# A change to a kernel

A Trainium2 kernel in raw Bass. Each change is traced through the code before it is run; then its result is given, and at the end why.

## The inputs

From the reference program:

~~~python
kernel_name = 'mk_conv_seq_d4_conv_nhwc512_r4_7338f1'
~~~

The reference program's inputs, by name, type and shape:

~~~text
x: float32 [8, 32, 32, 128]
L0_conv_gn_scale: float32 [128]
L0_conv_gn_bias: float32 [128]
L0_conv_w_qkv: float32 [128, 384]
L0_conv_w_out: float32 [128, 128]
L0_conv_b_out: float32 [128]
L1_conv_t: float32 [8]
L1_conv_gn_scale: float32 [128]
L1_conv_gn_bias: float32 [128]
L1_conv_w_qkv: float32 [128, 384]
L1_conv_b_qkv: float32 [384]
L1_conv_w_out: float32 [128, 128]
L1_conv_b_out: float32 [128]
L2_conv_ln_g: float32 [128]
L2_conv_ln_b: float32 [128]
L2_conv_Wq: float32 [128, 128]
L2_conv_bq: float32 [128]
L2_conv_Wk: float32 [128, 128]
L2_conv_bk: float32 [128]
L2_conv_Wv: float32 [128, 128]
L2_conv_bv: float32 [128]
L2_conv_Wp: float32 [128, 128]
L2_conv_bp: float32 [128]
L3_conv_gamma: float32 [128]
L3_conv_beta: float32 [128]
L3_conv_wq: float32 [128, 128]
L3_conv_bq: float32 [128]
L3_conv_wk: float32 [128, 128]
L3_conv_bk: float32 [128]
L3_conv_wv: float32 [128, 128]
L3_conv_bv: float32 [128]
L3_conv_wp: float32 [128, 128]
L3_conv_bp: float32 [128]
~~~

## The kernel

This version passes the check below. Parts that the changes do not touch are left out, as marked.

~~~python
from contextlib import ExitStack
import numpy as np
import concourse.bass as bass
from concourse import mybir
P = 128
IMAGES, TOKENS, CHANNELS = 8, 1024, 128
HEADS, HD = 8, 16
GROUP = 4
KT = TOKENS // P
HALF = TOKENS // 2
QT = KT // 2
LAYERS_WITH_HEADS = 2
HEAD_STAGES = [(0, 0), (0, 1)] + [s for i in range(IMAGES - 2) for s in ((1, i), (0, i + 2))] + [(1, 6), (1, 7)]
FULL_STAGES = [(2, 0), (2, 1)] + [s for i in range(IMAGES - 2) for s in ((3, i), (2, i + 2))] + [(3, 6), (3, 7)]
FULLS_AFTER = {4: 1, 6: 2, 8: 2, 10: 2, 12: 2, 14: 2, 15: 5}
ROUNDS_OF_STAGE = 4
# ... lines 17 to 19 left out
TILES = GROUP * KT
# ... lines 21 to 30 left out
PARTS = 2
PARTS_RING = 3
STACK = HD * len(Q_PART)
SHIFT = 2
SHIFTS = 2 * SHIFT
ROWS = P // 2
HEAD_PAIRS = HEADS // 2
STACK_COLUMNS = 2 * HEAD_PAIRS * TOKENS
F32, F32R = mybir.dt.float32, mybir.dt.float32r
ALU = mybir.AluOpType
ACT = mybir.ActivationFunctionType
AX_X = mybir.AxisListType.X
GN_STEPS, LN_STEPS = 9, 8
NO_BANK = ("stats", "apply", "lnstats0", "lnstats1", "lnapply0", "lnapply1")
SMALL = ("gn1", "gn2")
# ... lines 46 to 51 stand in the diff
NORM_FAST = ("stats", "gn1", "gn2", "apply")
def half_of(name):
    return int(name[-1]) if name[-1] in "01" else 0
def kind_of(name):
    return name if name in ("gn1", "gn2") else name.rstrip("01")
class Banks:
    def __init__(self):
        self.holders, self.last, self.count = [None] * BANKS, [-1] * BANKS, 0
    def take(self, choices, holder):
        chosen = min(choices, key=lambda banks: max(self.last[b] for b in banks))
        before = []
        for b in chosen:
            if self.holders[b] is not None and self.holders[b] not in before:
                before.append(self.holders[b])
            self.holders[b], self.last[b] = holder, self.count
        self.count += 1
# ... lines 68 to 77 left out
        if plan.in_pairs(item) and item[1] not in HALVES:
# ... lines 79 to 83 left out
class Plan:
# ... lines 85 to 105 left out
        self.order = self.first()
# ... lines 107 to 144 left out
    def place_chunks(self):
# ... lines 146 to 150 left out
        last = IMAGES - 1
        for i in range(IMAGES):
# ... lines 153 to 189 left out
            up = ["up", *NORM]
# ... lines 191 to 197 left out
    def place_tiles(self):
# ... lines 199 to 208 left out
        for b, (kind, _) in enumerate(self.beats):
            chunk = any(c[0] == "chunk" and c[1] in HALVES for c in self.extra.get(b, []))
# ... lines 211 to 221 left out
        done, at = [float(self.FIRST_TILES)], 0
        while at < ends:
            low, high, low_at, high_at, to = -1.0, 1e9, at, at, at
            while to < ends and low <= high:
                to += 1
                span = time[to] - time[at]
                if (least[to] - done[at]) / span >= low:
                    if (least[to] - done[at]) / span > high:
                        to, slope = high_at, high
                        break
                    low, low_at = (least[to] - done[at]) / span, to
                if (most[to] - done[at]) / span <= high:
                    if (most[to] - done[at]) / span < low:
                        to, slope = low_at, low
                        break
                    high, high_at = (most[to] - done[at]) / span, to
            else:
                to, slope = low_at, low
            done += [done[at] + slope * (time[b] - time[at]) for b in range(at + 1, to + 1)]
            at = to
        counts = [int(d + 1e-6) for d in done]
        at = {b: tiles[counts[b]:counts[b + 1]] for b in range(ends)}
        at[-1] = tiles[:self.FIRST_TILES]
        return at
    STACK_SLOTS = 11
    FULL_BEAT_WEIGHT = 1.1
# ... lines 248 to 264 stand in the diff
        for n in ("k0", "k1", "q0", "v0", "v1"):
            order.append(("chunk", n, 0, 1))
            order += tiles[at:at + 4]
            at += 4
            if n in SPLIT:
                order.append(("write", 1, SPLIT.index(n)))
        return order + tiles[at:]
    def tiles_of(self, b):
        groups = []
        for r, n in self.tiles.get(b, []):
            groups.append([("tile", r, n)])
            if n == 3 and r > 0 and ("shift", r - 1) not in self.shifted:
                groups[-1].append(("shift", r - 1))
                self.shifted.add(groups[-1][-1])
# ... lines 279 to 287 left out
    def beat(self, b):
        kind, n = self.beats[b]
        groups, extra = self.tiles_of(b), list(self.extra.get(b, []))
        kinds = [self.beats[a][0] if 0 <= a < len(self.beats) else None for a in range(b - 2, b + 3)]
        def take(count):
            taken = sum(groups[:count], [])
            del groups[:count]
            return taken
        if kind == "head":
# ... lines 297 to 299 left out
            pairs = [("pair", 2 * n), ("pair", 2 * n + 1)] if own else []
# ... lines 301 to 310 left out
            chunk = any(c[0] == "chunk" and c[1] not in NO_BANK for c in extra)
# ... lines 312 to 344 left out
        order = [] if kinds[1] == "head" else [("turn", n)]
# ... lines 346 to 372 left out
    def count(self):
        self.banks, self.before, banks, part = {}, {}, Banks(), "head"
        self.use, self.takes, self.chunks = {}, {}, []
        self.gn, self.ln, self.roots, self.tile_nth = {}, {}, {}, {}
# ... lines 377 to 380 left out
        self.parts_sent, sent = {}, [0] * PARTS_RING
        self.tmp_before, tmp_held = {}, None
        self.rows_first, self.split = {}, {}
# ... lines 384 to 390 left out
        for c, after in zip(on_tensor, on_tensor[1:]):
# ... lines 392 to 394 left out
        for item in self.order:
            kind = item[0]
            if kind == "tile":
                self.tile_nth[item] = len(self.tile_nth)
                rows = item[2] % 2
            if kind == "pair":
                self.rows_first[item] = 1 - rows
            part = part_of(item, part)
            if self.in_work(item) or self.in_pairs(item):
                taken = banks.take_for(self, item, part)
# ... lines 405 to 426 left out
        for b, (kind, n) in enumerate(self.beats):
# ... lines 428 to 434 left out
        for b, (kind, n) in enumerate(self.beats):
# ... lines 436 to 453 left out
        for item in self.order:
            use = None
            if item[0] == "load" and item[1] != 1:
                use = ("load", item[1])
            elif item[0] == "chunk" and item[1] == "lnapply0":
                use = ("ln", item[3])
            elif item[0] == "chunk" and item[1] == "up" and item[2] == 3:
                use = ("up", item[3])
            if use:
                self.tmp_before[use], tmp_held = tmp_held, use
    def taker(self, item):
        return "act" if item[0] == "chunk" and kind_of(item[1]) in TAKEN_BY_ACT else "dve"
def attention_blocks(nc, x, weights, vectors, averages, out):
    plan = Plan()
    with ExitStack() as ctx:
        def sb(name, shape, dt=F32):
            return ctx.enter_context(nc.sbuf_tensor(name, shape, dt))
        def psum(name, shape, dt=F32):
            return ctx.enter_context(nc.psum_tensor(name, shape, dt))
        def sem(name):
            return ctx.enter_context(nc.semaphore(name))
        w = sb("w", [P, weights.shape[1]])
        vec = sb("vec", [P, vectors.shape[1]])
        qbias = sb("qbias", [P, 4])
        obias = sb("obias", [P, 2])
# ... lines 479 to 484 stand in the diff
        h = sb("h", [P, TOKENS])
        x2tok = sb("x2tok", [P, KT, CHANNELS])
        y2 = sb("y2", [P, 2, KT, CHANNELS])
        q_full = sb("q_full", [P, 2, PARTS, TOKENS], F32R)
        k_full = sb("k_full", [P, 2, PARTS, TOKENS], F32R)
        v_full = sb("v_full", [P, 2, KT, CHANNELS])
        parts = sb("parts", [P, PARTS_RING, PARTS, HALF], F32R)
        q_stack = sb("q_stack", [P, STACK_COLUMNS], F32R)
        k_stack = sb("k_stack", [P, STACK_COLUMNS], F32R)
        v_heads = sb("v_heads", [P, 2, KT, HEADS * (HD + 1) + HD - 1])
        probs = sb("probs", [P, PROB_RING, GROUP, HALF])
# ... lines 496 to 502 left out
        stats = sb("stats", [P, KT, nc.vector.BN_STATS_DIM])
# ... lines 504 to 509 left out
        gscale = sb("gscale", [P, 1])
        gshift = sb("gshift", [P, 2])
# ... lines 512 to 514 left out
        qs = q_stack[:, :].rearrange("p (i a h t) -> p i a h t", i=2, a=2, h=HEAD_PAIRS)
# ... lines 516 to 526 left out
        def w_out(layer, g=0):
# ... lines 528 to 531 left out
        banks = psum("banks", [P, BANKS, HALF])
        outs = psum("outs", [P, HALF])
        k_scratch = nc.dram_tensor("k_scratch", [PARTS, HD, HEADS, 2, HALF], F32, kind="Internal").ap()
        q_scratch = nc.dram_tensor("q_scratch", [PARTS, HD, 2, HEADS, HALF], F32, kind="Internal").ap()
# ... lines 536 to 540 left out
        ones_ready = [sem("ones0_ready"), sem("ones1_ready")]
        zeros_ready = [sem("zeros0_ready"), sem("zeros1_ready")]
# ... lines 543 to 550 left out
        bank_full = sem("bank_full")
        taken_by = {n: sem(f"taken_by_{n}") for n in ("act", "dve")}
        gn_step = sem("gn_step")
        ln_step = sem("ln_step")
        rstd_ready = sem("rstd_ready")
        h_ready = sem("h_ready")
        skip_ready = sem("skip_ready")
        upper_ready = sem("upper_ready")
        lower_ready = sem("lower_ready")
# ... lines 560 to 565 stand in the diff
        shift_hi = sem("shift_hi")
        shift_in = [sem("shift0_in"), sem("shift1_in")]
        pair_full = sem("pair_full")
        exp_done = sem("exp_done")
        pv_done = sem("pv_done")
# ... lines 571 to 583 left out
        def taken(*chunk):
            item = chunk if chunk[0] == "shift" else ("chunk", *chunk)
            return taken_by[plan.taker(item)], plan.takes[item] + 1
        def bank_of(item):
            first, last = plan.banks[item][0], plan.banks[item][-1]
            if first == last:
                return banks[:, first, :]
            return banks[:, first:last + 1, :].rearrange("p a k -> p (a k)")
# ... lines 592 to 594 left out
        def tiles_of(half):
            return slice(QT * half, QT * (half + 1))
        def columns_of(half):
            return slice(HALF * half, HALF * (half + 1))
        def stack_half(i):
            return slice(STACK_COLUMNS // 2 * i, STACK_COLUMNS // 2 * (i + 1))
        def heads_of(r):
            return GROUP // 2 * (r // 2 % 2), r % 2, r // ROUNDS_OF_STAGE % 2
        def h_of(layer, i):
            return h1[:, i % 2, :] if layer == 1 else h[:, :]
        def normed_of(layer, i):
            return tmp_columns if layer == 3 else x0[:, i % 2, :]
        def loaded_image(i):
            return y2[:, 1, :, :] if i == 1 else tmp[:, :, :]
        def image_at(tensor, i):
            return tensor[i].rearrange("(p j) c -> p j c", j=KT)
# ... lines 611 to 617 stand in the diff
                both = to[:, plan.full_index[layer, i] % 2, :, columns_of(half_of(name))]
            return both[:, 0, :], both[:, 1, :]
        def bias_of(name, layer):
            return qbias[:, layer:layer + 1] if name[0] == "q" else vec_of(layer, 3)
        def split_done(name, layer, i):
            return lower_ready, plan.split[name, layer, i] + 1
        def y_done(layer, i, pairs_of_tiles):
            return f_y, QT * plan.full_index[layer, i] + pairs_of_tiles
        def tmp_free(use):
            before = plan.tmp_before[use]
            if before is None:
                return None
            if before[0] == "load":
                return taken("in", 0, before[1])
            if before[0] == "ln":
                return taken("back", 2, before[1])
            return h_ready, plan.gn[3, before[1]] + 1
# ... lines 635 to 644 stand in the diff
            return split_done(*before)
        with nc.Block() as block:
            @block.sync
            def _(sp):
                def load(i):
                    if i >= 2:
                        sp.wait_ge(*tmp_free(("load", i)))
                    sp.dma_start(loaded_image(i), image_at(x, i)).then_inc(image_loaded[i % 2], 16)
                def write(g, c):
                    n, half, at = SPLIT[c][0], half_of(SPLIT[c]), slot_of(SPLIT[c], *HEAD_STAGES[g])
                    sp.wait_ge(*split_done(SPLIT[c], *HEAD_STAGES[g]))
# ... lines 656 to 669 stand in the diff
                    for c in range(first, first + 2):
# ... lines 671 to 676 stand in the diff
                        for first, count in ((both, PARTS * HD), (again, HD)):
                            part = slice(ROWS * half + first, ROWS * half + first + count)
                            if n == "k":
                                rows = ks[part, g % 2, :, some, :].rearrange("r a m t -> r m (a t)")
                                heads = k_scratch.rearrange("b r (m h) a t -> h (b r) m (a t)", h=2)
                                heads = heads[half, 0:count, some, :]
                            else:
                                rows = qs[part, g % 2, at, :, :]
                                heads = q_scratch.rearrange("b r a (m h) t -> h a (b r) m t", h=2)[half, at, 0:count]
                            sp.dma_start(rows.bitcast(F32), heads).then_inc(stacked[piece], 16)
                def shift(r):
                    first, a, i = heads_of(r)
                    sp.wait_ge(*taken("shift", r))
                    for half in range(2):
                        for j in range(SHIFT):
                            at = ROWS * (half + 1) - SHIFT + j
                            row = qs[at:at + 1, i, a, first:first + GROUP // 2, :]
                            part = shift_parts[TILES // 4 * half:TILES // 4 * (half + 1), j, :]
                            sp.dma_start(row.rearrange("o h (n q) -> o (h n) q", n=QT).bitcast(F32),
                                         part.bitcast(F32)).then_inc(shift_in[r % 2], 16)
                def store(m):
# ... lines 698 to 702 left out
                    sp.wait_ge(f_y, m + 1)
                    sp.dma_start(image_at(out, i)[:, tiles, :], y2[:, i % 2, tiles, :]
                                 ).then_inc(y_stored[i % 2], 16)
                for item in plan.order:
# ... lines 707 to 709 left out
                    elif kind == "constants":
                        sp.dma_start(avg[:, :], averages).then_inc(averages_loaded, 16)
                        sp.dma_start(vec[:, :], vectors).then_inc(vectors_loaded, 16)
                        sp.dma_start(w[:, :], weights).then_inc(weights_loaded, 16)
                    elif kind == "merge":
                        sp.wait_ge(weights_loaded, 16)
                        columns = slice(12 * P, 16 * P)
                        for n in range(GROUP):
                            rows = slice(2 * HD * n, 2 * HD * n + HD)
                            to = w[2 * HD * n + HD:2 * HD * (n + 1), columns].rearrange("r (l g c) -> r l g c", l=2, g=2)
                            both = weights[rows, columns].rearrange("r (l g c) -> r l g c", l=2, g=2)
                            sp.dma_start(to[:, :, 0, :], both[:, :, 1, :]).then_inc(weights_merged, 16)
# ... lines 722 to 729 left out
                sp.wait_ge(y_stored[0], 16 * 2 * IMAGES // 2)
                sp.wait_ge(y_stored[1], 16 * (2 * (IMAGES // 2 - 1) + QT))
            @block.gpsimd
            def _(pool):
                def inverse_root(layer, i):
# ... lines 735 to 737 left out
                    else:
                        pool.wait_ge(*taken("gn2", layer, i))
                    nc.gpsimd.tensor_tensor(rstd[:, 0:n], var_eps[:, 0:n], minus_half[:, 0:n],
                                            ALU.pow).then_inc(rstd_ready, 1)
                def deviation(layer, i):
                    step0 = GN_STEPS * plan.gn[layer, i]
                    pool.wait_ge(*taken("gn1", layer, i))
                    nc.gpsimd.tensor_tensor(dev[:, :], mv[:, 0, 0:1], gmean[:, :], ALU.subtract
                                            ).then_inc(gn_step, 1)
                    pool.wait_ge(gn_step, step0 + 4)
                    nc.gpsimd.tensor_tensor(dev[:, :], dev[:, :], dev[:, :], ALU.mult).then_inc(gn_step, 1)
                    pool.wait_ge(gn_step, step0 + 5)
                    nc.gpsimd.tensor_tensor(var_in[:, :], dev[:, :], mv[:, 0, 1:2], ALU.add).then_inc(gn_step, 1)
                def scale_and_shift(layer, i):
                    step0 = GN_STEPS * plan.gn[layer, i]
                    pool.wait_ge(rstd_ready, plan.roots[layer, i] + 1)
                    if plan.gn[layer, i] > 0:
                        pool.wait_ge(h_ready, plan.gn[layer, i])
                    nc.gpsimd.tensor_tensor(gscale[:, :], rstd[:, 0:1], vec_of(layer, 0), ALU.mult
                                            ).then_inc(gn_step, 1)
                    pool.wait_ge(gn_step, step0 + 7)
                    nc.gpsimd.tensor_tensor(gshift[:, 0:1], gmean[:, :], gscale[:, :], ALU.mult
                                            ).then_inc(gn_step, 1)
                    pool.wait_ge(gn_step, step0 + 8)
                    nc.gpsimd.tensor_tensor(gshift[:, 1:2], vec_of(layer, 1), gshift[:, 0:1], ALU.subtract
# ... lines 763 to 770 stand in the diff
                    if r >= ROUNDS_OF_STAGE:
                        pool.wait_ge(o_ready, 2 * (r // ROUNDS_OF_STAGE - 1) + half + 1)
                    inv = o_inv[:, :].unsqueeze(2).to_broadcast([P, HALF // 32, HD])
                    nc.gpsimd.tensor_tensor(o_both[:, half, :, HD * g:HD * (g + 1)], o_turn[:, :, 0:HD], inv,
                                            ALU.mult).then_inc(o_scaled, 1)
                def add_bias(layer, i):
                    if layer == 2:
                        pool.wait_ge(ln_step, LN_STEPS * (plan.ln[layer, i] + 1))
                        to = x2tok[:, :, :]
                    else:
                        pool.wait_ge(*taken("up", 3, i))
                        to = y2[:, i % 2, :, :]
                    if plan.full_index[layer, i] == 0:
                        pool.wait_ge(biases_ready, 1)
                    bias = obias_row[:, layer - 2, :].unsqueeze(1).to_broadcast([P, KT, CHANNELS])
                    nc.gpsimd.tensor_tensor(to, to, bias, ALU.add).then_inc(skip_ready, 1)
# ... lines 787 to 792 stand in the diff
                    nc.gpsimd.tensor_tensor(lower, raw_of(name, layer, i), upper.bitcast(F32), ALU.subtract
                                            ).then_inc(lower_ready, 1)
                def fill_ones(i):
                    for rows in (slice(ROWS // 2, ROWS), slice(ROWS + ROWS // 2, P)):
                        nc.gpsimd.memset(k_stack[rows, stack_half(i)].bitcast(F32), 1.0).then_inc(ones_ready[i], 1)
                fill_ones(0)
                pool.wait_ge(ones_ready[0], 2)
                for item in plan.order:
# ... lines 801 to 803 left out
                    if kind != "chunk":
                        continue
                    name, layer, i = item[1:]
                    if name == "gn1":
                        deviation(layer, i)
                    elif name in ("gn2", "lnstats1"):
                        inverse_root(layer, i)
                        if name == "gn2":
# ... lines 812 to 818 stand in the diff
                            fill_ones(1)
                            pool.wait_ge(ones_ready[1], 2)
                    elif name == "lnapply1" or name == "up" and layer == 3:
# ... lines 822 to 827 stand in the diff
                    if kind not in TAKEN_BY_ACT:
                        return
                    bank = bank_of(item)
                    by_token = bank.rearrange("p (j c) -> p j c", c=CHANNELS)
# ... lines 832 to 837 stand in the diff
                        last = nc.scalar.copy(x2tok[:, :, :], by_token)
                    elif kind == "up":
                        if tmp_free(("up", i)):
                            act.wait_ge(*tmp_free(("up", i)))
                        last = nc.scalar.copy(tmp_columns, bank)
                    elif kind == "back":
                        last = nc.scalar.activation(h[:, :], bank, ACT.Identity,
                                                    bias=vec_of(layer, 1), scale=vec_of(layer, 0))
                    elif kind == "v" and layer < LAYERS_WITH_HEADS:
                        to = v_heads[:, plan.head_index[layer, i] % 2, tiles_of(half), 0:HEADS * (HD + 1)]
                        to = to.rearrange("p j (h d) -> p j h d", h=HEADS)[:, :, :, 0:HD]
                        last = nc.scalar.copy(to, by_token.rearrange("p j (h d) -> p j h d", h=HEADS))
                    elif kind == "v":
                        last = nc.scalar.copy(v_full[:, plan.full_index[layer, i] % 2, tiles_of(half), :], by_token)
# ... lines 852 to 858 left out
                    last.then_inc(taken_by["act"], 1)
                def shift(r):
                    act.wait_ge(bank_full, plan.use["shift", r] + 1)
# ... lines 862 to 885 left out
                def full_exp(n):
                    act.wait_ge(f_max, n + 1)
                    probs_free(("f_exp", n))
                    nc.scalar.activation(p_full[:, n % 2, :], bank_of(("scores", n)), ACT.Exp,
                                         bias=neg_max1[:, n % SUMS:n % SUMS + 1],
                                         accum_out=sum1[:, n % SUMS:n % SUMS + 1]).then_inc(f_exp, 1)
                def full_copy(n):
                    act.wait_ge(f_turned, n + 1)
                    m = n // 2
                    if n % 2 == 0:
                        probs_free(("turn", m))
                    nc.scalar.copy(pT_full[m % 2][:, :, P * (n % 2):P * (n % 2 + 1)],
# ... lines 898 to 903 stand in the diff
                        chunk(item)
                    elif kind == "shift":
                        shift(item[1])
                    elif kind == "pair":
# ... lines 908 to 913 left out
            def _(dve):
                def chunk(item):
                    _, name, layer, i = item
                    kind, half = kind_of(name), half_of(name)
                    if (layer, i) in plan.gn:
                        step0 = GN_STEPS * plan.gn[layer, i]
# ... lines 920 to 930 stand in the diff
                    elif kind == "gn1":
                        dve.wait_ge(bank_full, plan.use[item] + 1)
                        nc.vector.tensor_copy(gmean[:, :], bank_of(item)[:, 0:1]).then_inc(taken_by["dve"], 1)
                    elif kind == "gn2":
# ... lines 935 to 944 stand in the diff
                            dve.wait_ge(gn_step, GN_STEPS * (plan.norms_before[layer, i] - 1) + 6)
                        for j in range(QT * half, QT * (half + 1)):
                            last = nc.vector.bn_stats(stats[:, j, :], x2tok[:, j, :])
                        last.then_inc(ln_step, 1)
                        dve.wait_ge(ln_step, ln_step0 + 3 * half + 1)
                        for j in range(QT * half, QT * (half + 1)):
                            last = nc.vector.bn_aggr(mv[:, j, :], stats[:, j, :])
                        last.then_inc(ln_step, 1)
                        dve.wait_ge(ln_step, ln_step0 + 3 * half + 2)
                        nc.vector.tensor_scalar(var_eps[:, tiles_of(half)], mv[:, tiles_of(half), 1],
                                                LN_EPS, None, ALU.add).then_inc(ln_step, 1)
                    elif kind == "lnapply":
# ... lines 957 to 960 left out
                        for j in range(QT * half, QT * (half + 1)):
                            last = nc.vector.tensor_scalar(tmp[:, j, :], x2tok[:, j, :], mv[:, j, 0:1],
                                                           rstd[:, j:j + 1], ALU.subtract, ALU.mult)
                        last.then_inc(ln_step, 1)
                    elif kind == "out":
                        x_of = x0 if layer == 0 else h1
                        dve.wait_ge(bank_full, plan.use[item] + 1)
                        if (layer, i, half) == (0, 0, 0):
                            dve.wait_ge(biases_ready, 1)
# ... lines 970 to 978 stand in the diff
                                            shift_parts[:, 0, :].bitcast(F32), ALU.subtract
                                            ).then_inc(taken_by["dve"], 1)
                def tile_maximum(r, n):
                    t = plan.tile_nth["tile", r, n]
                    dve.wait_ge(tile_full, t + 1)
                    column = TILES // 2 * (n % 2) + n // 2
                    nc.vector.tensor_reduce(part_max[:, r % 2, column:column + 1], bank_of(("tile", r, n)),
# ... lines 986 to 991 left out
                def turn_outputs(r):
# ... lines 993 to 998 left out
                    nc.vector.reciprocal(o_inv[:, :], o_turn[:, :, HD]).then_inc(o_inverse, 1)
                def turn_back(r):
                    dve.wait_ge(o_scaled, r + 1)
                    if r > ROUNDS_OF_STAGE:
# ... lines 1003 to 1005 left out
                        dve.wait_ge(bank_full, plan.use["chunk", *last_out] + 1)
                    elif r % 2:
                        dve.wait_ge(bank_full, plan.use["chunk", "out0", *HEAD_STAGES[0]] + 1)
                    nc.vector.transpose(oT[:, :],
                                        o_both[:, r % 2, :, :].rearrange("p b c -> p (b c)")).then_inc(o_ready, 1)
                def full_max(n):
                    dve.wait_ge(f_scores, n + 1)
                    nc.vector.tensor_reduce(neg_max1[:, n % SUMS:n % SUMS + 1],
                                            bank_of(("scores", n)), AX_X, ALU.max, negate=True).then_inc(f_max, 1)
# ... lines 1015 to 1018 left out
                def full_output(m):
# ... lines 1020 to 1022 left out
                    if m % QT == 0:
# ... lines 1024 to 1026 left out
                    for j in range(2):
                        n = 2 * m + j
                        t = n % KT
                        skip = x2tok[:, t, :] if layer == 2 else y2[:, i % 2, t, :]
                        last = nc.vector.scalar_tensor_tensor(
                            y2[:, i % 2, t, :], outs[:, P * j:P * (j + 1)],
# ... lines 1033 to 1039 stand in the diff
                    nc.vector.tensor_scalar(qbias[:, layer:layer + 1], vec_of(layer, 2), scale, None, ALU.mult
                                            ).then_inc(qbias_ready, 1)
                for item in plan.order:
                    kind = item[0]
                    if kind == "chunk":
                        chunk(item)
                    elif kind == "biases":
                        nc.vector.memset(v_heads[:, :, :, HD:HEADS * (HD + 1):HD + 1], 1.0)
                        nc.vector.memset(v_heads[:, :, :, HEADS * (HD + 1):], 1.0)
                        dve.wait_ge(weights_loaded, 16)
                        for layer in (2, 3):
                            nc.vector.tensor_scalar(w_of(layer, 0), w_of(layer, 0), FULL_SCALE, None, ALU.mult
# ... lines 1052 to 1081 left out
            def _(pe):
                def wait_for_banks(item, k=0):
                    for before in plan.before[item][k]:
# ... lines 1085 to 1092 left out
                        elif before[0] == "shift":
                            pe.wait_ge(*taken(*before))
                        else:
                            pe.wait_ge(*taken(*before[1:]))
# ... lines 1097 to 1100 left out
                def product(item, to, weights, moving):
                    if item not in plan.by_columns:
                        return nc.tensor.matmul(to, weights, moving, start=True, stop=True)
                    for n in range(P // 32):
                        some = slice(32 * n, 32 * (n + 1))
                        last = nc.tensor.matmul(to[some, :], weights[:, some], moving, start=True, stop=True)
                    return last
                def chunk(item):
# ... lines 1109 to 1112 left out
                    bank = bank_of(item)
# ... lines 1114 to 1117 left out
                    elif kind == "up" and layer == 2:
                        pe.wait_ge(*taken("out1", 1, i))
                        last = turn(bank, range(KT), lambda j: h1[:, i % 2, P * j:P * (j + 1)])
                    elif kind == "up":
                        pe.wait_ge(*y_done(2, i, QT))
                        last = turn(bank, range(KT), lambda j: y2[:, i % 2, j, :])
                    elif kind == "back":
                        pe.wait_ge(ln_step, LN_STEPS * (plan.ln[layer, i] + 1))
                        last = turn(bank, range(KT), lambda j: tmp[:, j, :])
                    elif kind == "gn1":
                        pe.wait_ge(gn_step, GN_STEPS * plan.gn[layer, i] + 3)
                        last = product(item, bank[:, 0:1], group_avg[layer], mv[:, 0, 0:1])
                    elif kind == "gn2":
                        pe.wait_ge(gn_step, GN_STEPS * plan.gn[layer, i] + 6)
                        last = product(item, bank[:, 0:1], group_avg[layer], var_in[:, :])
                    elif kind in ("q", "k", "v"):
# ... lines 1134 to 1140 stand in the diff
                            if (layer, i) == (2, 0):
                                pe.wait_ge(products_kept, 2)
                            for j in range(QT):
                                t = QT * half + j
                                last = product(item, bank[:, P * j:P * (j + 1)],
                                               h_of(layer, i)[:, P * t:P * (t + 1)], w_of(layer, 2))
                        else:
                            if (name, layer, i) == ("q0", 2, 0):
                                pe.wait_ge(scaled_ready, 2)
                            last = product(item, bank, w_of(layer, "qk".index(kind)),
                                           h_of(layer, i)[:, columns_of(half)])
                    elif kind == "out":
                        pe.wait_ge(weights_merged, 16 * GROUP)
                        pe.wait_ge(o_ready, 2 * plan.head_index[layer, i] + half + 1)
                        last = product(item, bank, w_out(layer), oT[:, :])
                    last.then_inc(bank_full, 1)
                def shift(r):
                    wait_for_banks(("shift", r))
                    pe.wait_ge(max_ready, r + 1)
                    to = bank_of(("shift", r))[0:TILES // 2, 0:P]
                    if ("shift", r) in plan.by_columns:
                        last = nc.tensor.matmul(to, neg_max[:, r % 2, :], ident, start=True, stop=True)
                    else:
                        last = nc.tensor.transpose(to, neg_max[:, r % 2, :], ident)
                    last.then_inc(bank_full, 1)
                def score_tile(r, n):
                    first, a, i = heads_of(r)
                    heads, t, keys, half = first + n // (2 * KT), n // 4 % QT, n // 2 % 2, n % 2
# ... lines 1169 to 1175 stand in the diff
                def pair(t):
                    u, n = t // 2, t % 2
                    r, key = u // KT, u % KT
                    first, a, i = heads_of(r)
                    if key == 0 and n == 0:
                        pe.wait_ge(shift_in[r % 2], 16 * SHIFTS * (r // 2 + 1))
                    for k, half in enumerate(halves_of(t)):
                        rows = slice(ROWS * half, ROWS * (half + 1))
                        wait_for_banks(("pair", t), k)
                        nc.tensor.matmul(banks[:, plan.banks["pair", t][k], :],
                                         ks[rows, i, key // QT, first + n, P * (key % QT):P * (key % QT + 1)],
                                         qs[rows, i, a, first + n, :], start=True, stop=True).then_inc(pair_full, 1)
                def wait_for_outs(before):
                    if before is None:
# ... lines 1190 to 1194 left out
                def values(u, start, count):
                    r, key = u // KT, u % KT
                    first, a, i = heads_of(r)
                    columns = slice(HALF // 2 * start, HALF // 2 * (start + count))
# ... lines 1199 to 1213 left out
                def full_scores(n):
                    k, layer, i = full_stage(n)
                    if n % KT == 0:
                        pe.wait_ge(*split_done("k1", layer, i))
                        pe.wait_ge(*split_done("q1", layer, i))
# ... lines 1219 to 1232 left out
                def full_values(m, step):
                    at, layer, i = full_stage(2 * m)
                    j = step // QT
                    if step == 0:
                        pe.wait_ge(*taken("v1", layer, i))
# ... lines 1238 to 1245 left out
                def biases():
                    pe.wait_ge(vectors_loaded, 16)
                    pe.wait_ge(columns_ready, 4)
                    pe.wait_ge(weights_merged, 16 * GROUP)
                    for g in range(2):
                        nc.tensor.matmul(outs[:, 0:1], w_out(1, g), vec[:, 20 + g:21 + g], start=g == 0, stop=g == 1)
                    for n in range(2):
                        to = outs[:, P * (n + 1):P * (n + 2)]
# ... lines 1254 to 1284 left out
def kernel(**inputs):
# ... lines 1286 to 1293 left out
    def padded(w):
        n = w.shape[1]
        rows = np.zeros((HEADS, 2 * HD, n), w.dtype)
# ... lines 1297 to 1327 left out
~~~

## The check

Each version is built for the chip and then run in the instruction-level simulator with its race detector on. The run must end, and the outputs must be finite and agree with the reference within bounds. A version can fail by a data race, a semaphore race, a deadlock, NaN or inf, wrong values, a read of memory that it has not written, or a refusal by the build. The simulator fills memory that was never written with NaN and refuses most reads of bytes that still belong to an earlier tile. The race detector takes semaphore waits and drains, with what follows from them, as order. Queue order serves between TensorE's matmuls and transposes, except in the row-tile case below; on another engine it does not order a compute instruction's write after an earlier compute instruction's read, whatever the distance. It also counts as data races, when nothing orders them, two engines on one PSUM bank and 32-partition quadrant, reads included; two matmuls from different row tiles of one tiling mode into one bank and quadrant; and two Pool instructions in which different Q7 cores both read or both write the same 16 partitions, the cores being counted from each operand's start partition. A wait on an engine's compute instruction covers its earlier compute instructions. Most reads of SBUF or PSUM bytes last written under another tensor's name are refused, padding included.

## Change 1, to the kernel above

~~~diff
--- before.py
+++ after.py
@@ -46,6 +46,7 @@
 TAKEN_BY_ACT = ("in", "up", "back", "v", "k", "q")
 PROJECTIONS = ("k0", "k1", "q0", "q1", "v0", "v1")
 SPLIT = ("k0", "k1", "q0", "q1")
+LENT = ("q1", 0, 0)
 HALVES = PROJECTIONS + ("out0", "out1")
 COLUMNS = HALVES + SMALL
 NORM = ("stats", "", "gn1", "", "gn2", "", "apply")
@@ -248,17 +249,16 @@
     DUE_BEFORE = 3
     def first(self):
         order = [("load", 0), ("constants",), ("load", 1), ("merge",)]
-        order += [("chunk", n, 0, 0) for n in ("in", *NORM_FAST)]
-        for n in ("k0", "k1", "q0", "v0", "v1", "q1"):
+        order += [("chunk", n, 0, 0) for n in ("in", *NORM_FAST)] + [("chunk", "in", 0, 1)]
+        for n in ("k0", "k1", "q0", "q1", "v0", "v1"):
             order.append(("chunk", n, 0, 0))
             if n in SPLIT:
                 order.append(("write", 0, SPLIT.index(n)))
             if n == "q0":
-                order += [("read", 0, "k0"), ("read", 0, "q0")]
+                order.append(("read", 0, "k0"))
             elif n == "q1":
-                order += [("read", 0, "q1"), ("read", 0, "k1")]
-        order += [("chunk", n, 0, 1) for n in ("in", "stats")] + [("biases",)]
-        order += [("chunk", n, 0, 1) for n in NORM_FAST[1:]]
+                order += [("read", 0, "q0"), ("read", 0, "q1"), ("read", 0, "k1")]
+        order += [("chunk", n, 0, 1) for n in NORM_FAST] + [("biases",)]
         tiles = sum(self.tiles_of(-1), [])
         at = 8
         order += tiles[:at]
@@ -479,6 +479,7 @@
         obias_row = sb("obias_row", [P, 2, CHANNELS])
         avg = sb("avg", [P, 3 * P])
         minus_half = sb("minus_half", [P, KT])
+        zero = sb("zero", [P, 1])
         tmp = sb("tmp", [P, KT, CHANNELS])
         x0 = sb("x0", [P, 2, TOKENS])
         h1 = sb("h1", [P, 2, TOKENS])
@@ -560,6 +561,10 @@
         scaled_ready = sem("scaled_ready")
         parts_out = [sem(f"parts{n}_out") for n in range(PARTS_RING)]
         stacked = {n: sem(f"{n}_stacked") for n in SPLIT}
+        first_out = [sem(f"first_{n}_out") for n in SPLIT[:3]]
+        first_queries = sem("first_queries")
+        first_h = sem("first_h")
+        zero_ready = sem("zero_ready")
         tile_full = sem("tile_full")
         tile_max = sem("tile_max")
         max_ready = sem("max_ready")
@@ -611,7 +616,9 @@
         def full_stage(n):
             return (n // KT, *FULL_STAGES[n // KT])
         def parts_of(name, layer, i):
-            if layer < LAYERS_WITH_HEADS:
+            if (name, layer, i) == LENT:
+                both = v_full[:, 0, :, :].rearrange("p (b k) c -> p b (k c)", b=PARTS).bitcast(F32R)
+            elif layer < LAYERS_WITH_HEADS:
                 both = parts[:, slot_of(name, layer, i), :, :]
             else:
                 to = q_full if name[0] == "q" else k_full
@@ -635,10 +642,12 @@
         def slot_of(name, layer, i):
             return plan.split[name, layer, i] % PARTS_RING
         def raw_of(name, layer, i):
+            if (name, layer, i) == LENT:
+                return v_full[:, 0, QT:KT, :].rearrange("p k c -> p (k c)")
             return parts[:, slot_of(name, layer, i), 1, :].bitcast(F32)
         def slot_free(name, layer, i):
             before = plan.slot_before[name, layer, i]
-            if before is None:
+            if before is None or (name, layer, i) == LENT:
                 return None
             if before[1] < LAYERS_WITH_HEADS:
                 return parts_out[slot_of(name, layer, i)], 16 * PARTS * plan.parts_sent[before]
@@ -656,14 +665,58 @@
                     if g > 0:
                         sp.wait_ge(stacked[n + "0"], 64 * g)
                         sp.wait_ge(stacked[n + "1"], 64 * g)
+                    if g == 0 and SPLIT[c] != "q1":
+                        write_heads(c, 0, first_out[c])
+                        return
                     for part in range(PARTS):
                         to = k_scratch[part, :, :, half, :] if n == "k" else q_scratch[part, :, half, :, :]
                         to = to.rearrange("r h t -> h r t")
-                        sp.dma_start(to, parts[:, at, part, :].bitcast(F32)).then_inc(parts_out[at], 16)
+                        home = parts_of(SPLIT[c], *HEAD_STAGES[g])[part]
+                        sp.dma_start(to, home.bitcast(F32)).then_inc(parts_out[at], 16)
+                def write_heads(c, group, signal):
+                    n, half = SPLIT[c][0], half_of(SPLIT[c])
+                    heads = slice(GROUP * group, GROUP * (group + 1))
+                    for part in range(PARTS):
+                        to = k_scratch[part, :, heads, half, :] if n == "k" else q_scratch[part, :, half, heads, :]
+                        to = to.rearrange("r h t -> h r t")
+                        home = parts_of(SPLIT[c], 0, 0)[part][ROWS * group:ROWS * (group + 1), :]
+                        sp.dma_start(to, home.bitcast(F32)).then_inc(signal, 16)
+                def read_first_queries(group, signal):
+                    pairs = slice(GROUP // 2 * group, GROUP // 2 * (group + 1))
+                    for half in range(2):
+                        for row, count in ((HD, PARTS * HD), (0, HD)):
+                            part = slice(ROWS * half + row, ROWS * half + row + count)
+                            heads = q_scratch.rearrange("b r a (m h) t -> h a (b r) m t", h=2)[half, 0, 0:count, pairs]
+                            sp.dma_start(qs[part, 0, 0, pairs, :].bitcast(F32), heads).then_inc(signal, 16)
+                def read_first(piece):
+                    if piece == "k0":
+                        sp.wait_ge(ones_ready[0], 2)
+                        for c in (0, 1):
+                            sp.wait_ge(first_out[c], 16 * PARTS)
+                        read_rows(0, "k0")
+                        sp.wait_ge(zeros_ready[0], 2)
+                        sp.wait_ge(first_out[2], 16 * PARTS)
+                        read_first_queries(0, first_queries)
+                        for c in (0, 1, 2):
+                            write_heads(c, 1, parts_out[slot_of(SPLIT[c], 0, 0)])
+                    elif piece == "q0":
+                        sp.wait_ge(parts_out[slot_of("q0", 0, 0)], 16 * PARTS)
+                        read_first_queries(1, stacked["q0"])
+                    elif piece == "q1":
+                        sp.wait_ge(zeros_ready[0], 3)
+                        sp.wait_ge(parts_out[slot_of(*LENT)], 16 * PARTS * plan.parts_sent[LENT])
+                        read_rows(0, "q1")
+                    else:
+                        for c in (0, 1):
+                            sp.wait_ge(parts_out[slot_of(SPLIT[c], 0, 0)], 16 * PARTS)
+                        read_rows(0, "k1")
                 def read(g, piece):
+                    if g == 0:
+                        read_first(piece)
+                        return
                     n, at = piece[0], half_of(piece)
                     first = 0 if n == "k" else 2
-                    if g < 2:
+                    if g == 1:
                         sp.wait_ge((ones_ready if n == "k" else zeros_ready)[g], 2)
                     if g >= 2:
                         sp.wait_ge(pair_full, 4 * STAGE_SLOTS * (g - 1))
@@ -671,6 +724,9 @@
                         if n == "k" or c % 2 == at:
                             part = (SPLIT[c], *HEAD_STAGES[g])
                             sp.wait_ge(parts_out[slot_of(*part)], 16 * PARTS * plan.parts_sent[part])
+                    read_rows(g, piece)
+                def read_rows(g, piece):
+                    n, at = piece[0], half_of(piece)
                     some = slice(HEAD_PAIRS // 2 * at, HEAD_PAIRS // 2 * (at + 1))
                     both, again = (0, PARTS * HD) if n == "k" else (HD, 0)
                     for half in range(2):
@@ -763,8 +819,9 @@
                                             ).then_inc(gn_step, 1)
                 def apply(layer, i):
                     pool.wait_ge(gn_step, GN_STEPS * (plan.gn[layer, i] + 1))
-                    nc.gpsimd.tensor_scalar(h_of(layer, i), normed_of(layer, i), gscale[:, :], gshift[:, 1:2],
-                                            ALU.mult, ALU.add).then_inc(h_ready, 1)
+                    some = columns_of(1) if (layer, i) == (0, 0) else slice(0, TOKENS)
+                    nc.gpsimd.tensor_scalar(h_of(layer, i)[:, some], normed_of(layer, i)[:, some], gscale[:, :],
+                                            gshift[:, 1:2], ALU.mult, ALU.add).then_inc(h_ready, 1)
                 def scale_outputs(r):
                     g, half = r // 2 % 2, r % 2
                     pool.wait_ge(o_inverse, r + 1)
@@ -787,6 +844,8 @@
                 def split(name, layer, i):
                     n = plan.split[name, layer, i]
                     upper, lower = parts_of(name, layer, i)
+                    if n == len(SPLIT):
+                        pool.wait_ge(lower_ready, n)
                     pool.wait_ge(*taken(name, layer, i))
                     nc.gpsimd.tensor_copy(upper, raw_of(name, layer, i)).then_inc(upper_ready, 1)
                     pool.wait_ge(upper_ready, n + 1)
@@ -812,7 +871,7 @@
                             scale_and_shift(layer, i)
                     elif name == "apply":
                         apply(layer, i)
-                    elif name in SPLIT:
+                    elif name in SPLIT and (layer, i) != (0, 0):
                         split(name, layer, i)
                         if (name, layer, i) == ("q0", 0, 1):
                             pool.wait_ge(*split_done(name, layer, i))
@@ -822,6 +881,11 @@
                         add_bias(layer, i)
             @block.scalar
             def _(act):
+                def fill_zeros(i, row):
+                    rows = slice(row + ROWS // 2, row + ROWS)
+                    nc.scalar.copy(q_stack[rows, stack_half(i)],
+                                   zero[rows, :].to_broadcast([ROWS // 2, STACK_COLUMNS // 2])
+                                   ).then_inc(zeros_ready[i], 1)
                 def chunk(item):
                     _, name, layer, i = item
                     kind, half = kind_of(name), half_of(name)
@@ -832,6 +896,10 @@
                     act.wait_ge(bank_full, plan.use[item] + 1)
                     if kind == "in":
                         last = nc.scalar.copy(x0[:, i % 2, :], bank)
+                        if i == 0:
+                            last.then_inc(taken_by["act"], 1)
+                            fill_zeros(1, ROWS)
+                            return
                     elif kind == "up" and layer == 2:
                         if i > 0:
                             act.wait_ge(*y_done(2, i - 1, QT))
@@ -898,6 +966,8 @@
                                    bank_of(("turn", n)).rearrange("p (k q) -> p k q", q=P)).then_inc(f_copied, 1)
                 act.wait_ge(exponents_ready, 1)
                 nc.scalar.copy(neg_max1[:, :], minus_half[:, :])
+                act.wait_ge(zero_ready, 1)
+                fill_zeros(1, 0)
                 for item in plan.order:
                     kind = item[0]
                     if kind == "chunk":
@@ -920,11 +990,16 @@
                     if (layer, i) in plan.ln:
                         ln_step0 = LN_STEPS * plan.ln[layer, i]
                     if kind == "stats":
-                        dve.wait_ge(*taken({0: "in", 1: "out1", 3: "up"}[layer], 0 if layer == 1 else layer, i))
+                        normed = normed_of(layer, i)
+                        if (layer, i) == (0, 0):
+                            dve.wait_ge(bank_full, plan.use["chunk", "in", 0, 0] + 1)
+                            normed = bank_of(("chunk", "in", 0, 0))
+                        else:
+                            dve.wait_ge(*taken({0: "in", 1: "out1", 3: "up"}[layer], 0 if layer == 1 else layer, i))
                         if step0 > 0:
                             dve.wait_ge(gn_step, step0)
                         for t in range(2):
-                            nc.vector.bn_stats(stats[:, t, :], normed_of(layer, i)[:, columns_of(t)]
+                            nc.vector.bn_stats(stats[:, t, :], normed[:, columns_of(t)]
                                                ).then_inc(gn_step, 1)
                         dve.wait_ge(gn_step, step0 + 2)
                         nc.vector.bn_aggr(mv[:, 0, :], stats[:, 0:2, :]).then_inc(gn_step, 1)
@@ -935,10 +1010,16 @@
                         dve.wait_ge(bank_full, plan.use[item] + 1)
                         nc.vector.tensor_scalar(var_eps[:, 0:1], bank_of(item)[:, 0:1], GN_EPS, None, ALU.add
                                                 ).then_inc(taken_by["dve"], 1)
-                        if (layer, i) == (0, 0):
-                            fill_zeros(0, ROWS)
-                            fill_zeros(1, 0)
-                            fill_zeros(1, ROWS)
+                    elif kind == "apply" and (layer, i) == (0, 0):
+                        dve.wait_ge(gn_step, GN_STEPS)
+                        dve.wait_ge(*taken("in", 0, 0))
+                        nc.vector.tensor_scalar(h[:, columns_of(0)], x0[:, 0, columns_of(0)], gscale[:, :],
+                                                gshift[:, 1:2], ALU.mult, ALU.add).then_inc(first_h, 1)
+                        fill_zeros(0, ROWS, slice(0, STACK_COLUMNS // 4))
+                    elif name in SPLIT and (layer, i) == (0, 0):
+                        split(name, layer, i)
+                        if name == "q1":
+                            fill_zeros(0, ROWS, slice(STACK_COLUMNS // 4, STACK_COLUMNS // 2))
                     elif kind == "lnstats":
                         if half == 0:
                             dve.wait_ge(*taken("up", layer, i))
@@ -970,9 +1051,17 @@
                         nc.vector.scalar_tensor_tensor(x_of[:, i % 2, columns_of(half)], bank_of(item),
                                                        obias[:, layer:layer + 1], x_of[:, i % 2, columns_of(half)],
                                                        ALU.add, ALU.add).then_inc(taken_by["dve"], 1)
-                def fill_zeros(i, row):
+                def fill_zeros(i, row, columns):
                     rows = slice(row + ROWS // 2, row + ROWS)
-                    nc.vector.memset(q_stack[rows, stack_half(i)].bitcast(F32), 0.0).then_inc(zeros_ready[i], 1)
+                    nc.vector.memset(q_stack[rows, columns].bitcast(F32), 0.0).then_inc(zeros_ready[i], 1)
+                def split(name, layer, i):
+                    n = plan.split[name, layer, i]
+                    upper, lower = parts_of(name, layer, i)
+                    dve.wait_ge(*taken(name, layer, i))
+                    nc.vector.tensor_copy(upper, raw_of(name, layer, i)).then_inc(upper_ready, 1)
+                    dve.wait_ge(upper_ready, n + 1)
+                    nc.vector.tensor_tensor(lower, raw_of(name, layer, i), upper.bitcast(F32), ALU.subtract
+                                            ).then_inc(lower_ready, 1)
                 def shift(r):
                     dve.wait_ge(shift_hi, r + 1)
                     nc.vector.tensor_tensor(shift_parts[:, 1, :], bank_of(("shift", r))[0:TILES // 2, 0:P],
@@ -1033,7 +1122,8 @@
                             inv1[:, n % SUMS:n % SUMS + 1], skip, ALU.mult, ALU.add)
                     last.then_inc(f_y, 1)
                 nc.vector.memset(minus_half[:, :], -0.5).then_inc(exponents_ready, 1)
-                fill_zeros(0, 0)
+                nc.vector.memset(zero[:, :], 0.0).then_inc(zero_ready, 1)
+                fill_zeros(0, 0, stack_half(0))
                 dve.wait_ge(vectors_loaded, 16)
                 for layer in range(4):
                     scale = 1.0 if layer < LAYERS_WITH_HEADS else FULL_SCALE
@@ -1134,7 +1224,10 @@
                         if layer == 2:
                             pe.wait_ge(*taken("back", 2, i))
                         else:
-                            pe.wait_ge(h_ready, plan.gn[layer, i] + 1)
+                            if (name, layer, i) == ("k0", 0, 0):
+                                pe.wait_ge(first_h, 1)
+                            else:
+                                pe.wait_ge(h_ready, plan.gn[layer, i] + 1)
                         if (layer, i) == (0, 0):
                             pe.wait_ge(weights_loaded, 16)
                         if kind == "v":
@@ -1169,7 +1262,12 @@
                     rows = slice(ROWS * half, ROWS * (half + 1) - SHIFT)
                     if n == 0:
                         for piece in (("k0", "q0"), ("q1",), ("k1",), ())[r % ROUNDS_OF_STAGE]:
-                            pe.wait_ge(stacked[piece], 64 * (r // ROUNDS_OF_STAGE + 1))
+                            if (r, piece) == (0, "q0"):
+                                pe.wait_ge(first_queries, 64)
+                            else:
+                                pe.wait_ge(stacked[piece], 64 * (r // ROUNDS_OF_STAGE + 1))
+                        if r == 2:
+                            pe.wait_ge(stacked["q0"], 64)
                     wait_for_banks(("tile", r, n))
                     nc.tensor.matmul(bank_of(("tile", r, n)), qs[rows, i, a, heads, P * t:P * (t + 1)],
                                      ks[rows, i, keys, heads, :], start=True, stop=True).then_inc(tile_full, 1)
~~~

### Trace

1. Hunks in order.
- `LENT` names q1 of stage (0,0).
- `first()`: "in" of (0,1) moves before the projections, q1 before v0/v1, the reads regroup, and `stats` (0,1) goes back to its norm.
- New SBUF `zero [P,1]`; semaphores `first_out` (3), `first_queries`, `first_h`, `zero_ready`.
- `parts_of`, `raw_of`, `slot_free`: LENT lives in `v_full[:, 0]`.
- SP: `write_heads`, `read_first_queries`, `read_first` for g = 0, and `read_rows`.
- Pool: `apply` (0,0) only columns 512:1024; `split` skips (0,0) and gains a wait at n = 4.
- ACT: `fill_zeros(1, ...)` by copies from `zero`.
- DVE: `stats` (0,0) reads the PSUM of "in"; `apply` (0,0) does columns 0:512; the splits of (0,0); zero fills in column pieces.
- PE: k0 (0,0) waits on `first_h`; `score_tile` waits on `first_queries`, and at r = 2 on `stacked["q0"]`.

2. Zero fills. DVE: `memset(zero)` increments `zero_ready`, then `fill_zeros(0, 0, stack_half(0))` makes `zeros_ready[0]` 1, the piece in `apply` makes 2, the piece after q1 makes 3. All come from one engine in program order. ACT waits `zero_ready` 1, copies into partitions 32:64 and later 96:128 of stack half 1, source [32,1] broadcast to 4096 columns, both starts quadrant aligned. SBUF-to-SBUF is legal on ACT. `zeros_ready[1]` reaches 2. Fine.

3. SP chain for g = 0. Writes k0, k1, q0 send group 0 on `first_out[c]`, 2 DMAs = 32 = `16 * PARTS`. `read_first("k0")` waits 32 on those of k0 and k1, reads key rows, then waits `zeros_ready[0]` 2 and 32 on that of q0 and reads queries of group 0: 4 DMAs = 64 on `first_queries`, the value PE awaits. It then sends group 1 on `parts_out` of slots 0, 1, 2. Next `write(0, q1)` adds 32 on `parts_out[0]`. Does slot 0 mix two in-flight sources? The q1 read waits 16 * 2 * `parts_sent[LENT]` = 64, both complete; the k1 read's wait for 32 comes after it on SP. For q0, slot 2 has 32 and `stacked["q0"]` gets 64. Can SP block DVE? The third zero piece follows DVE's split of q1, which needs only ACT's q1 copy. No cycle appears.

4. Split engines. DVE performs n = 0..3, so `upper_ready` and `lower_ready` reach 4. Pool's first split, n = 4, waits `lower_ready` 4, hence its increments cannot be confused with DVE's. DVE's q1 split writes `v_full[:, 0]` columns 0:512 and reads 512:1024 as raw, then overwrites the raw place with the lower part element by element, as the `parts` layout does. `v_full` is 1024 columns per buffer, so [P,2,512] fits.

5. `h` halves. DVE writes 0:512 with `first_h`, Pool writes 512:1024 with `h_ready`. PE waits `first_h` at k0, then `h_ready` 1 at k1 and later, so both halves are covered. Can Pool overwrite `gscale` for (0,1) while DVE still reads it? `inverse_root(0,1)` waits on `taken("gn2", 0, 1)`, a DVE instruction after DVE's `apply`; the wait covers the earlier ones. Ordered.

6. `stats` (0,0). DVE now has `dve.wait_ge(bank_full, plan.use["chunk", "in", 0, 0] + 1)` and runs `bn_stats` on `bank_of(("chunk", "in", 0, 0))`, columns 0:512 and 512:1024, i.e. two PSUM banks, all four quadrants. Who else touches these banks after that count? ACT's `chunk`: `act.wait_ge(bank_full, plan.use[item] + 1)` followed by `nc.scalar.copy(x0[:, i % 2, :], bank)`, the same two banks on 128 partitions. Both engines are released by the same increment of PE. Before its copy ACT waited only on `exponents_ready` and `zero_ready`, which DVE raises long before `stats`; DVE has no wait on `taken_by["act"]` here, since that wait moved into the `else`. Nothing on ACT waits for `gn_step`. So an ACT read and a DVE read of one bank and quadrant are unordered. The Trainium skill's PSUM page says read against read of two engines on one bank and quadrant collides, ScalarE with VectorE included. The check counts it as a race.

7. Second consequence of the moved wait. Pool's `apply` (0,0) waits only `gn_step` 9, then reads `x0[:, 0, 512:1024]`, written by ACT. Previously `gn_step` 1 implied `taken("in", 0, 0)`; now `stats` reads PSUM, and the chain gn1, deviation, gn2, `inverse_root`, scale carries no printed wait on ACT's copy. DVE's own `apply` does wait `taken("in", 0, 0)`, but after `gn_step` 9 and without signalling Pool first. The read of `x0` by Pool is therefore also unordered with ACT's write in the printed lines; the left-out lines 735 to 737 of `inverse_root` are not shown.

8. Remaining: PE's r = 2 wait for `stacked["q0"]` 64 is met by `read_first("q0")`; r = 0 uses heads pairs 0:2 of a = 0, r = 1 the q1 half. `ones_ready[0]` 2 is raised by Pool at its start. No hang there.

9. Weighing: no build refusal or deadlock was found. The bank conflict of step 6 rests entirely on printed lines and holds on every schedule for the detector, since no path joins the two reads; it sits at the first norm. Step 7 adds an SBUF read against a write. The forecast is a data race.

Verdict before the run: it fails with a data race (chance of passing: 4 in 100).

### Result

The version failed with a data race.

~~~text
PsumBankConflict: PSUM bank conflict (core 0): Activation READ(banks) and the earlier DVE READ(banks) both use PSUM bank 0, partitions 0-31, and nothing orders them: the earlier instruction is DVE instruction #8 and engine Activation is only synchronized with DVE instructions through #2.
Prior Instruction I-8426 : DVE BNStats wait:S[bank_full]>=1 out=[dt.float32@stats_set:[[48, 128], [1, 6]]] in=[dt.float32@banks_set:[[3584, 128], [1, 512]]]  update:S[gn_step]++1
Current Instruction I-2327 : ACT TensorCopy wait:S[bank_full]>=1 out=[dt.float32@x0_set:[[2048, 128], [1, 1024]]] in=[dt.float32@banks_set:[[3584, 128], [1, 1024]]]  update:S[taken_by_act]++1
~~~

## Trying a fix

Step 6 holds: DVE BNStats I-8426 and ACT TensorCopy I-2327, each behind bank_full>=1, read PSUM bank 0. ACT's copy must follow both bn_stats, gn_step 2, keeping the PSUM source. Step 7's unordered x0 read needs Pool to wait on the "in" copy.

~~~diff
--- before.py
+++ after.py
@@ -820,4 +820,6 @@
                 def apply(layer, i):
                     pool.wait_ge(gn_step, GN_STEPS * (plan.gn[layer, i] + 1))
+                    if (layer, i) == (0, 0):
+                        pool.wait_ge(*taken("in", 0, 0))
                     some = columns_of(1) if (layer, i) == (0, 0) else slice(0, TOKENS)
                     nc.gpsimd.tensor_scalar(h_of(layer, i)[:, some], normed_of(layer, i)[:, some], gscale[:, :],
@@ -896,4 +898,6 @@
                     act.wait_ge(bank_full, plan.use[item] + 1)
                     if kind == "in":
+                        if i == 0:
+                            act.wait_ge(gn_step, 2)
                         last = nc.scalar.copy(x0[:, i % 2, :], bank)
                         if i == 0:
~~~

ACT's copy now follows both PSUM reads, and Pool's half of the first apply follows the copy. The third gn_step increment comes after DVE's own wait for 2, so it cannot be confused with the counted ones. No printed DVE line before stats waits for ACT, so no cycle is seen. The remaining risk is a hidden fault in the borrowed q1 buffer, the split DMAs or left-out lines. Chance of passing: 80 in 100.

The patched version passed the check.

The run confirms that both orders together pass; it was not run on a chip. The patch cures the bank fault and keeps `stats` on PSUM. It gives up any overlap of ACT's copy with `bn_stats`, though columns 512:1024 lie in another bank and could be copied during the first pass if the second pass waited for that copy. Pool's added wait was not tested alone, and the cause states step 7's race without its caveat on left-out lines 735 to 737.

## Why change 1 failed

The deciding rule is in the check's text: two engines on one PSUM bank and quadrant need an order, reads included. Before the change, DVE waited for `taken("in", ...)` and then read `x0` in SBUF, so ACT alone read these banks, and that wait also stood before every later step of the norm.

A chip can be harmed where the two reads overlap: by the Trainium skill's PSUM page such colliding readers mostly get wrong data. This kernel on a chip: not run.

The trace in hindsight. The forecast was right, and step 6 decided it. Step 7's second fault, Pool's read of `x0[:, 0, 512:1024]` unordered with ACT's copy, is named by no message and rests partly on the left-out lines of `inverse_root`, as the step says; it stays likely. The patched version orders that read by a wait of Pool's own, so its run does not show whether the fault was there.

To carry over. When a change makes one engine read a PSUM bank directly instead of another engine's SBUF copy, check that the two reads of each bank and quadrant are ordered, and that readers of the copy did not depend on the wait that was dropped.
